# A change to a kernel

A Trainium2 kernel in raw Bass. Each change is traced through the code before it is run; then its result is given, and at the end why.

## The inputs

From the reference program:

~~~python
kernel_name = 'mk_recurrent_d1_jaxref_r4_ee35cf'
_drawn_inputs = setup_inputs
def setup_inputs(seed: int=0):
    np.random.seed(seed)
    _w = jnp.asarray
    def _L0_attn_setup():
        import jax, jax.numpy as jnp
        import numpy as np
        N_HEADS = 16
        ROPE_BASE = 10000.0
        def _rope(x):
            B, L, H, Dh = x.shape
            half = Dh // 2
            inv_freq = 1.0 / ROPE_BASE ** (jnp.arange(0, half, dtype=jnp.float32) / half)
            ang = jnp.arange(L, dtype=jnp.float32)[:, None] * inv_freq[None, :]
            cos = jnp.concatenate([jnp.cos(ang), jnp.cos(ang)], axis=-1).astype(x.dtype)
            sin = jnp.concatenate([jnp.sin(ang), jnp.sin(ang)], axis=-1).astype(x.dtype)
            cos = cos[None, :, None, :]
            sin = sin[None, :, None, :]
            x1, x2 = (x[..., :half], x[..., half:])
            rot = jnp.concatenate([-x2, x1], axis=-1)
            return x * cos + rot * sin
        key = jax.random.key(seed)
        k1, k2, k3 = jax.random.split(key, 3)
        B, L, D = (2, 512, 256)
        x = jax.random.normal(k1, (B, L, D), dtype=jnp.float32)
        w_qkv = jax.random.normal(k2, (3 * D, D), dtype=jnp.float32) * D ** (-0.5)
        w_out = jax.random.normal(k3, (D, D), dtype=jnp.float32) * D ** (-0.5)
        return {'x': x, 'w_qkv': w_qkv, 'w_out': w_out}
    _L0_attn_in = _L0_attn_setup()
    def _L0_ffn_setup():
        import jax, jax.numpy as jnp
        import numpy as np
        B, S, H, E, D = (4, 1024, 256, 8, 64)
        key = jax.random.key(seed)
        k0, k1, k2, k3, k4 = jax.random.split(key, 5)
        scale_h = 1.0 / np.sqrt(H)
        scale_d = 1.0 / np.sqrt(D)
        return {'x': jax.random.normal(k0, (B, S, H), dtype=jnp.float32), 'gate_w': jax.random.normal(k1, (E, H), dtype=jnp.float32) * scale_h, 'wg': jax.random.normal(k2, (E, H, D), dtype=jnp.float32) * scale_h, 'wu': jax.random.normal(k3, (E, H, D), dtype=jnp.float32) * scale_h, 'wd': jax.random.normal(k4, (E, D, H), dtype=jnp.float32) * scale_d}
    _L0_ffn_in = _L0_ffn_setup()
    _d = {'L0_attn_x': _L0_attn_in['x'], 'L0_attn_w_qkv': _L0_attn_in['w_qkv'], 'L0_attn_w_out': _L0_attn_in['w_out'], 'L0_ffn_gate_w': _L0_ffn_in['gate_w'], 'L0_ffn_wg': _L0_ffn_in['wg'], 'L0_ffn_wu': _L0_ffn_in['wu'], 'L0_ffn_wd': _L0_ffn_in['wd']}
    _x0 = _d['L0_attn_x']
    _d['L0_attn_x'] = jax.random.normal(jax.random.fold_in(jax.random.key(seed), 1), (2, 2048, 256), dtype=_x0.dtype)
    del _x0
    return _d
def setup_inputs(seed=0):
    import zlib
    import numpy as np
    out = dict(_drawn_inputs(seed))
    spreads = {}
    factors = {}
    for name, (base, spread) in spreads.items():
        noise = np.random.default_rng([zlib.crc32(name.encode()), seed]).standard_normal(out[name].shape)
        drawn = base * np.exp(spread * noise) if base else spread * noise
        out[name] = jnp.asarray(drawn.astype(out[name].dtype))
    for name, factor in factors.items():
        out[name] = (out[name] * factor).astype(out[name].dtype)
    return out
~~~

## The kernel

This version passes the check below. Parts that the changes do not touch are left out, as marked.

~~~python
import concourse.bass as bass
from concourse import mybir
from contextlib import ExitStack
def layer_kernel(nc, x_in, w_in, wout_in, wg_in, wu_in, wd_in, rope_in, ident_in, rank_in, out):
    F32, BF16 = mybir.dt.float32, mybir.dt.bfloat16
    ALU, ACT, AX = mybir.AluOpType, mybir.ActivationFunctionType, mybir.AxisListType
    B, L, D = 2, 2048, 256
    H, DH = 16, 16
    E, DE = 8, 64
    P = 128
    NT = B * L // P
    GT = 4
    NG = NT // GT
    W = GT * P
    KC = D // P
    NX = 4
    EC = E * DE // P
    QK = 2 * D
    VG = D + E
    NPART = 3
    QPARTS = (0, 0, 0, 1, 1, 1, 2)
    KPARTS = (0, 1, 2, 0, 1, 2, 0)
    KR = DH * len(QPARTS)
    KS = KR + NPART
    NM = NPART * 2 * KC
    HM = NM // 2
    NH = B * H
    KB = L // P
    QT = L // W
    SCALE = DH ** -0.5
    EPS = 1e-5
    STORES = QT + 1
    LOADS = 7
# ... lines 34 to 36 left out
    with ctx:
        def sb(name, shape, dt=F32):
            return ctx.enter_context(nc.sbuf_tensor(name, shape, dt))
        def sem(name):
            return ctx.enter_context(nc.semaphore(name))
        parts_d = nc.dram_tensor("parts_d", (NPART, 2, D, B * L), BF16, kind="Internal").ap()
        shift_d = nc.dram_tensor("shift_d", (NPART, NH * L), BF16, kind="Internal").ap()
        onum_d = nc.dram_tensor("onum_d", (B, D, L), F32, kind="Internal").ap()
        orec_d = nc.dram_tensor("orec_d", (B, H, L), F32, kind="Internal").ap()
# ... lines 46 to 62 left out
        ARENA = 21504
# ... lines 64 to 111 left out
        ps = ctx.enter_context(nc.psum_tensor("ps", [P, 8, 512], F32))
        def bank_b(i):
            return ps[:, i, :].bitcast(BF16)
# ... lines 115 to 124 left out
        qkv_out = sem("qkv_out")
        rope_done = sem("rope_done")
        pt_done = sem("pt_done")
        pt_out = sem("pt_out")
        parts_stored = sem("parts_stored")
        hit_ready = sem("hit_ready")
        choice_ready = sem("choice_ready")
        g_done = sem("g_done")
        mask_done = sem("mask_done")
        u_done = sem("u_done")
        relu_done = sem("relu_done")
        masked = sem("masked")
        squared = sem("squared")
        inter_ready = sem("inter_ready")
        wd_done = sem("wd_done")
        ey_ready = sem("ey_ready")
        gate_ready = sem("gate_ready")
# ... lines 142 to 144 left out
        a_reduced = [sem(f"a_reduced{i}") for i in range(2)]
# ... lines 146 to 151 left out
        exp_done = [sem(f"exp_done{i}") for i in range(2)]
        pv_done = [sem(f"pv_done{i}") for i in range(2)]
        v_staged = [sem(f"v_staged{i}") for i in range(2)]
        o_out = [sem(f"o_out{i}") for i in range(2)]
        o_stored = [sem(f"o_stored{i}") for i in range(2)]
# ... lines 157 to 161 left out
        NW = 8
        NP = NH // 2
        NB2 = KB // 2
        ENDT = KB // 2
        SETUP_STEPS = 8
        block = ctx.enter_context(nc.Block())
        def stack_loads(eng, b, h, s, done, shift_row=None):
            for qk, stack, order in ((0, qst, QPARTS), (1, kst, KPARTS)):
                for i in range(2):
                    dst = stack[s][3 * DH * i:3 * DH * (i + 1), :]
                    if qk == 0:
                        src = parts_d[order[3 * i], qk, bass.ds(h * DH, DH), bass.ds(b * L, L)]
                        src = src.unsqueeze(0).to_broadcast([3, DH, L])
                    else:
                        src = parts_d[:, qk, bass.ds(h * DH, DH), bass.ds(b * L, L)]
                    eng.dma_start(dst, src).then_inc(done, 16)
                src = parts_d[order[6], qk, bass.ds(h * DH, DH), bass.ds(b * L, L)]
                eng.dma_start(stack[s][6 * DH:7 * DH, :], src).then_inc(done, 16)
            if shift_row is not None:
                eng.dma_start(qst[s][KR:KS, :], shift_d[:, bass.ds(shift_row, L)]).then_inc(done, 16)
        @block.sync
        def _(sp):
            n = NT // NX
            for i in range(NX):
                sp.dma_start(x_sb[:, i * n:(i + 1) * n, :], x_v[:, i * n:(i + 1) * n, :]).then_inc(x_loaded[i], 16)
            with sp.Fori(0, NG) as g:
                sp.wait_ge(pt_out, g * (2 * GT) + 2 * GT)
                sp.dma_start(parts_d.rearrange("a k (c p) t -> p (a k c) t", p=P)[:, :, bass.ds(g * W, W)],
                             pst).then_inc(parts_stored, 16)
            sp.wait_ge(parts_stored, 16 * NG)
            sp.wait_ge(gate_ready, 2 * NG)
            sp.wait_ge(consts_ready, 2)
            def a_pair(b, j, s, pi):
                stack_loads(sp, b, j * 2 + s, s, a_loaded[s])
            for s in range(2):
                a_pair(0, 0, s, 0)
            with sp.Fori(1, H // 2) as j:
                for s in range(2):
                    sp.wait_ge(a_scored, (j * 2 + s - 1) * KB)
                    a_pair(0, j, s, j)
            with sp.Fori(0, H // 2) as j:
                for s in range(2):
                    sp.wait_ge(a_scored, (j * 2 + s + H - 1) * KB)
                    a_pair(1, j, s, j)
            sp.wait_ge(mrow_ready, NPART)
            sp.dma_start(shift_d.rearrange("a (c r q) -> r a c q", r=P, q=P),
                         mrow.rearrange("p a (c q) -> p a c q", q=P)).then_inc(shift_stored, 16)
            sp.wait_ge(shift_stored, 16)
            def load(b, j, s, n):
                stack_loads(sp, b, j * 2 + s, s, loaded[s], shift_row=n * L)
            def store(b, j, s, pi):
                sp.wait_ge(o_out[s], pi + 1)
                h = j * 2 + s
                for c in range(QT):
                    sp.dma_start(onum_d[b, bass.ds(h * DH, DH), c * W:(c + 1) * W],
                                 osb[s][32 * c + 1:32 * c + 1 + DH, :]).then_inc(o_stored[s], 16)
                sp.dma_start(orec_d[b, bass.ds(h, 1), :].rearrange("d (c t) -> (d c) t", c=QT),
                             orc[s][0:P:32, :]).then_inc(o_stored[s], 16)
            for s in range(2):
                load(0, 0, s, s)
            with sp.Fori(1, H // 2) as j:
                for s in range(2):
                    sp.wait_ge(scored_half[1], j * (2 * KB) + (s - 1) * KB)
                    load(0, j, s, j * 2 + s)
                    store(0, j - 1, s, j - 1)
            for s in range(2):
                sp.wait_ge(scored_half[1], H * KB + (s - 1) * KB)
                load(1, 0, s, H + s)
                store(0, H // 2 - 1, s, H // 2 - 1)
            with sp.Fori(1, H // 2) as j:
                for s in range(2):
                    sp.wait_ge(scored_half[1], j * (2 * KB) + (H + s - 1) * KB)
                    load(1, j, s, j * 2 + s + H)
                    store(1, j - 1, s, j + (H // 2 - 1))
            for s in range(2):
                store(1, H // 2 - 1, s, NP - 1)
            for s in range(2):
                sp.wait_ge(o_stored[s], 16 * STORES * NP)
            def end_load(b):
                for c in range(KC):
                    sp.dma_start(onum[:, c, :], onum_d[b, c * P:(c + 1) * P, :]).then_inc(end_loaded, 16)
                    src = orec_d[b, c * P // DH:(c + 1) * P // DH, :].unsqueeze(1).to_broadcast([P // DH, DH, L])
                    sp.dma_start(orec[:, c, :], src).then_inc(end_loaded, 16)
            end_load(0)
            sp.wait_ge(proj_done, ENDT)
            end_load(1)
        @block.scalar
        def _(act):
            for dst, src in ((ident, ident_in), (w_sb, w_in), (wg_sb, wg_in), (wu_sb, wu_in), (rope, rope_in),
                             (rank, rank_in), (wd_sb, wd_in), (wo_sb, wout_in)):
                act.dma_start(dst[:], src).then_inc(weights_loaded, 16)
            act.wait_ge(var_ready, 1)
            nc.scalar.activation(tmp[:, 3, :], tmp[:, 2, :], ACT.Sqrt).then_inc(std_ready, 1)
            def xt_copy(n, s):
                for i in range(2):
                    act.wait_ge(xt_done, n * 2 + (i + 1))
                    nc.scalar.copy(xnT[s][:, :, i * 2 * P:(i + 1) * 2 * P],
                                   ps[:, 6 + i, :].rearrange("p (k t) -> p k t", k=KC)).then_inc(xt_out, 1)
            def group(n, s, has_next):
                if True:
                    act.wait_ge(rope_done, n * GT)
                    act.wait_ge(hit_ready, n)
                for j in range(GT):
                    o = 2 * (j % 2)
                    act.wait_ge(qkv_done, n * GT + (j + 1))
                    nc.scalar.copy(qk_s[j], ps[:, o, :])
                    nc.scalar.activation(qk_q[j], ps[:, o, :], ACT.Square)
                    nc.scalar.copy(v_sb[:, bass.ds(n * GT + j, 1), :], ps[:, o + 1, 0:D].unsqueeze(1))
                    nc.scalar.copy(logit[:, j, :], ps[:, o + 1, D:VG]).then_inc(qkv_out, 1)
                if has_next:
                    xt_copy(n + 1, 1 - s)
                for c in range(EC):
                    act.wait_ge(g_done, n * EC + (c + 1))
                    act.wait_ge(masked, n * EC + max(c - 1, 0))
                    nc.scalar.activation(hid[c % 2], ps[:, 2 * (c % 2), :], ACT.Relu).then_inc(relu_done, 1)
                    for i in range(2):
                        if c == 0 and i == 0:
                            act.wait_ge(parts_stored, n * 16)
                        act.wait_ge(pt_done, (n * GT + c) * 2 + i + 1)
                        nc.scalar.copy(pst[:, i * HM:(i + 1) * HM, c * P:(c + 1) * P],
                                       bank_b(5)[:, 0:HM * P].rearrange("p (m t) -> p m t", m=HM)).then_inc(pt_out, 1)
                        if i == 0:
                            act.wait_ge(masked, n * EC + (c + 1))
                            act.wait_ge(inter_ready, n * EC + max(c - 1, 0))
                            nc.scalar.activation(hid_q[c % 2], hid_m[c % 2], ACT.Square).then_inc(squared, 1)
                for i in range(2):
                    act.wait_ge(gate_ready, n * 2)
                    act.wait_ge(wd_done, n * 2 + (i + 1))
                    nc.scalar.activation(ey[i], ps[:, 6 + i, :].rearrange("p (t d) -> p t d", d=D), ACT.Exp,
                                         scale=-1.0).then_inc(ey_ready, 1)
            xt_copy(0, 0)
            with act.Fori(0, NG // 2 - 1) as gp:
                for s in range(2):
                    group(gp * 2 + s, s, True)
            group(NG - 2, 0, True)
            group(NG - 1, 1, False)
            with act.Fori(0, NP) as pi:
                for s in range(2):
                    for kb in range(KB):
                        g = pi * (2 * KB) + (s * KB + kb)
                        act.wait_ge(pv_done[kb % 2], pi * KB + (s * NB2 + kb // 2))
                        for u in range(2):
                            act.wait_ge(scored_half[u], g + 1)
                            nc.scalar.activation(prob[kb % 2][:, 2 * u * W:2 * (u + 1) * W].rearrange(
                                "p (a t) -> p a t", a=2), ps[:, 2 * u:2 * u + 2, :], ACT.Exp,
                                scale=SCALE).then_inc(exp_done[u], 1)
            for b in range(B):
                for i in range(ENDT):
                    n = b * ENDT + i
                    act.wait_ge(res_ready[i % 2], n // 2 + 1)
                    act.dma_start(out_v[:, 2 * n:2 * n + 2, :], res[i % 2]).then_inc(res_stored[i % 2], 16)
            for i in range(2):
                act.wait_ge(res_stored[i], 16 * B * ENDT // 2)
        @block.vector
        def _(dve):
            base, count = [0], [0]
            def link(ins):
                count[0] += 1
                ins.then_inc(dve_step, 1)
                dve.wait_ge(dve_step, base[0] + count[0])
            def memset_ones():
                for s in range(2):
                    nc.vector.memset(vst[s], 1.0)
                    nc.vector.memset(kst[s][96:KS, :], 1.0).then_inc(consts_ready, 1)
            for i in range(NX):
                dve.wait_ge(x_loaded[i], 16)
                with dve.Fori(0, NT // NX) as t:
                    nc.vector.bn_stats(stats[:, bass.ds(t + i * (NT // NX), 1), :],
                                       x_sb[:, bass.ds(t + i * (NT // NX), 1), :]).then_inc(stats_done, 1)
            dve.wait_ge(stats_done, NT)
            link(nc.vector.tensor_tensor(mean[:], stats[:, :, 1], stats[:, :, 4], ALU.add))
            link(nc.vector.tensor_scalar(mean[:], mean[:], 0.5, None, ALU.mult))
# ... lines 334 to 343 left out
            def norm(n, s, first=False):
                if not first:
                    dve.wait_ge(xt_done, n * 2 - 2)
                for j in range(GT):
                    t = bass.ds(n * GT + j, 1)
                    ins = nc.vector.tensor_scalar(xn[s][:, j, :], x_sb[:, t, :], mean[:, t], rstd[:, t],
                                                  ALU.subtract, ALU.mult)
                ins.then_inc(xn_ready, 1)
            def rotate(n, j):
                t = n * GT + j
                tab = rope[:, bass.ds(t, 1), :]
                hd = DH // 2
                dve.wait_ge(qkv_out, t + 1)
                dve.wait_ge(rope_done, t)
                q2 = qk_s[j].rearrange("p (h d) -> p h d", d=hd)
                q4 = qk_s[j].rearrange("p (h a d) -> p h a d", a=2, d=hd)
                b4 = rb.rearrange("p (h a d) -> p h a d", a=2, d=hd)
# ... lines 361 to 365 left out
                                             tab[:, :, hd:2 * hd].to_broadcast([P, QK // DH, hd]), ALU.mult))
                link(nc.vector.tensor_tensor(rq, ra, rb, ALU.add))
                if j < 2:
                    dve.wait_ge(pt_done, n * (2 * GT))
                else:
                    dve.wait_ge(pt_done, t * 2 - 2)
                part = parts[j % 2]
                link(nc.vector.tensor_copy(part[:, 0, :], rq))
                link(nc.vector.tensor_tensor(ra, rq, part[:, 0, :], ALU.subtract))
                link(nc.vector.tensor_copy(part[:, 1, :], ra))
                nc.vector.tensor_tensor(part[:, 2, :], ra, part[:, 1, :], ALU.subtract).then_inc(rope_done, 1)
            def route(n):
                dve.wait_ge(qkv_out, n * GT + GT)
                dve.wait_ge(hit_ready, n)
                full = [P, GT, E]
                link(nc.vector.tensor_reduce(best, logit, AX.X, ALU.max))
                link(nc.vector.tensor_tensor(hit, logit, best.unsqueeze(2).to_broadcast(full), ALU.is_equal))
                link(nc.vector.tensor_tensor(hit, hit, rank[:].unsqueeze(1).to_broadcast(full), ALU.mult))
                link(nc.vector.tensor_reduce(best, hit, AX.X, ALU.max))
                dve.wait_ge(choice_ready, n)
                nc.vector.tensor_tensor(won, hit, best.unsqueeze(2).to_broadcast(full),
                                        ALU.is_equal).then_inc(hit_ready, 1)
            def expert(n, c):
                m = n * EC + c
                dve.wait_ge(relu_done, m + 1)
                dve.wait_ge(mask_done, m + 1)
                dve.wait_ge(squared, n * EC + max(c - 1, 0))
                nc.vector.tensor_tensor(hid_m[c % 2], hid[c % 2], ps[:, 4, :], ALU.mult).then_inc(masked, 1)
                dve.wait_ge(squared, m + 1)
                dve.wait_ge(u_done, m + 1)
                if c == 0:
                    dve.wait_ge(wd_done, n * 2)
                nc.vector.tensor_tensor(inter[:, c, :], hid_q[c % 2], ps[:, 1 + 2 * (c % 2), :],
                                        ALU.mult).then_inc(inter_ready, 1)
            def silu(n):
                for i in range(2):
                    dve.wait_ge(ey_ready, n * 2 + (i + 1))
                    link(nc.vector.tensor_scalar(ey[i], ey[i], 1.0, None, ALU.add))
                    link(nc.vector.reciprocal(ey[i], ey[i]))
                    nc.vector.tensor_tensor(gate[:, bass.ds(n * GT + 2 * i, 2), :],
                                            ps[:, 6 + i, :].rearrange("p (t d) -> p t d", d=D), ey[i],
                                            ALU.mult).then_inc(gate_ready, 1)
            STEPS = 4 * 5 + 4 + 4
            def group(n, s, has_next):
                rotate(n, 0)
                if has_next:
                    norm(n + 1, 1 - s)
                rotate(n, 1)
                route(n)
                expert(n, 0)
                rotate(n, 2)
                expert(n, 1)
                rotate(n, 3)
                expert(n, 2)
                expert(n, 3)
                silu(n)
            assert count[0] == SETUP_STEPS
            norm(0, 0, first=True)
            with dve.Fori(0, NG // 2 - 1) as gp:
# ... lines 425 to 427 left out
                assert count[0] == 2 * STEPS
            base[0], count[0] = SETUP_STEPS + (NG - 2) * STEPS, 0
            group(NG - 2, 0, True)
            group(NG - 1, 1, False)
            dve.wait_ge(parts_stored, 16 * NG)
            memset_ones()
            with dve.Fori(0, NP) as pi:
                for s in range(2):
                    for t in range(KB):
                        m = pi * (2 * KB) + (s * KB + t)
                        dve.wait_ge(a_scored, m + 1)
                        o = 4 * (t % 2)
                        nc.vector.tensor_reduce(negm[:, bass.ds(m, 1)], ps[:, o:o + 4, :], AX.XY, ALU.max,
                                                negate=True).then_inc(a_reduced[t % 2], 1)
            for i in range(2):
                dve.wait_ge(a_reduced[i], NH * NB2)
            link(nc.vector.tensor_copy(mpart[:, 0, :], negm[:]))
            link(nc.vector.tensor_tensor(mres, negm[:], mpart[:, 0, :], ALU.subtract))
            link(nc.vector.tensor_copy(mpart[:, 1, :], mres))
            nc.vector.tensor_tensor(mpart[:, 2, :], mres, mpart[:, 1, :], ALU.subtract).then_inc(mparts_ready, 1)
            for a in range(NPART):
                dve.wait_ge(mt_done, a + 1)
                nc.vector.tensor_copy(mrow[:, a, :], bank_b(a)[:, 0:NH * KB]).then_inc(mrow_ready, 1)
            with dve.Fori(0, NP) as pi:
                for s in range(2):
                    dve.wait_ge(pv_done[1], pi * KB + (s + 1) * NB2)
                    dve.wait_ge(o_stored[s], pi * (16 * STORES))
                    nc.vector.tensor_copy(osb[s], ps[:, 4 + s, :])
                    for c in range(QT):
                        ins = nc.vector.reciprocal(orc[s][32 * c:32 * c + 1, :], ps[32 * c:32 * c + 1, 4 + s, :])
                    ins.then_inc(o_out[s], 1)
            base[0], count[0] = base[0] + count[0], 0
            for b in range(B):
# ... lines 461 to 473 left out
                                            ALU.add).then_inc(res_ready[i % 2], 1)
        @block.gpsimd
        def _(pool):
            with pool.Fori(0, NG) as n:
                pool.wait_ge(hit_ready, n + 1)
                pool.wait_ge(mask_done, n * EC)
                many = won.unsqueeze(3).to_broadcast([P, GT, E, DE])
                nc.gpsimd.tensor_tensor(choice, many, many, ALU.mult).then_inc(choice_ready, 1)
            def stage(b, j, s, pi):
                pool.wait_ge(o_out[s], pi)
                h = j * 2 + s
                pool.wait_ge(consts_ready, 2)
                nc.gpsimd.tensor_copy(vst[s][:, :, 1:1 + DH],
                                      v_sb[:, b * KB:(b + 1) * KB, bass.ds(h * DH, DH)]).then_inc(v_staged[s], 1)
            pool.wait_ge(consts_ready, 2)
            for b in range(B):
                with pool.Fori(0, H // 2) as j:
                    for s in range(2):
                        stage(b, j, s, j + b * (H // 2))
        @block.tensor
        def _(pe):
            pe.wait_ge(weights_loaded, 16 * NW)
            pe.wait_ge(dve_step, SETUP_STEPS)
            def transpose_x(n, s):
                pe.wait_ge(xn_ready, n + 1)
                for j in range(GT):
                    for k in range(KC):
                        last = nc.tensor.transpose(ps[:, 6 + j // 2, (2 * k + j % 2) * P:(2 * k + j % 2 + 1) * P],
                                                   xn[s][:, j, k * P:(k + 1) * P], ident[:])
                    if j % 2:
                        last.then_inc(xt_done, 1)
            def group(n, s, has_next):
                pe.wait_ge(xt_out, n * 2 + 2)
                for j in range(GT):
                    o = 2 * (j % 2)
                    if j < 2:
                        pe.wait_ge(inter_ready, n * EC)
                    else:
                        pe.wait_ge(qkv_out, n * GT + j - 1)
                    for k in range(KC):
                        xt = xnT[s][:, k, j * P:(j + 1) * P]
                        nc.tensor.matmul(ps[:, o, :], xt, w_sb[:, k, 0:QK], start=(k == 0), stop=(k == KC - 1))
                        last = nc.tensor.matmul(ps[:, o + 1, 0:VG], xt, w_sb[:, k, QK:QK + VG],
                                                start=(k == 0), stop=(k == KC - 1))
                    last.then_inc(qkv_done, 1)
                pe.wait_ge(gate_ready, n * 2)
                if has_next:
                    transpose_x(n + 1, 1 - s)
                for c in range(EC):
                    m = n * EC + c
                    o = 2 * (c % 2)
                    if c < 2:
                        pe.wait_ge(qkv_out, n * GT + (c + 3))
                    else:
                        pe.wait_ge(inter_ready, m - 1)
                    for k in range(KC):
                        last = nc.tensor.matmul(ps[:, o, :], wg_sb[:, k, c * P:(c + 1) * P], xnT[s][:, k, :],
                                                start=(k == 0), stop=(k == KC - 1))
                    last.then_inc(g_done, 1)
                    if c == 0:
                        pe.wait_ge(choice_ready, n + 1)
                    pe.wait_ge(masked, m)
                    for j in range(GT):
                        last = nc.tensor.matmul(ps[:, 4, j * P:(j + 1) * P],
                                                choice[:, j, :, :].rearrange("p e d -> p (e d)")[:, c * P:(c + 1) * P],
                                                ident_b[:], start=True, stop=True)
                    last.then_inc(mask_done, 1)
                    for i in range(2):
                        if i == 0:
                            pe.wait_ge(rope_done, m + 1)
                        else:
                            for k in range(KC):
                                last = nc.tensor.matmul(ps[:, o + 1, :], wu_sb[:, k, c * P:(c + 1) * P],
                                                        xnT[s][:, k, :], start=(k == 0), stop=(k == KC - 1))
                            last.then_inc(u_done, 1)
                        pe.wait_ge(pt_out, m * 2 + i)
                        for q in range(HM):
                            a, kc = divmod(i * HM + q, 2 * KC)
                            last = nc.tensor.transpose(bank_b(5)[:, q * P:(q + 1) * P],
                                                       parts[c % 2][:, a, kc * P:(kc + 1) * P], ident_b[:])
                        last.then_inc(pt_done, 1)
                pe.wait_ge(inter_ready, n * EC + EC)
                if has_next:
                    pe.wait_ge(xt_out, n * 2 + 4)
                for j in range(GT):
                    for c in range(EC):
                        last = nc.tensor.matmul(ps[:, 6 + j // 2, (j % 2) * D:(j % 2 + 1) * D],
                                                inter[:, c, j * P:(j + 1) * P], wd_sb[:, c, :],
                                                start=(c == 0), stop=(c == EC - 1))
                    if j % 2:
                        last.then_inc(wd_done, 1)
            transpose_x(0, 0)
            with pe.Fori(0, NG // 2 - 1) as gp:
                for s in range(2):
                    group(gp * 2 + s, s, True)
            group(NG - 2, 0, True)
            group(NG - 1, 1, False)
            pe.wait_ge(pt_out, 2 * NT)
            pe.wait_ge(gate_ready, 2 * NG)
            with pe.Fori(0, NP) as pi:
                for s in range(2):
                    pe.wait_ge(a_loaded[s], pi * (16 * (LOADS - 1)) + 16 * (LOADS - 1))
                    for t in range(KB):
                        pe.wait_ge(a_reduced[t % 2], pi * KB + (s * NB2 + t // 2))
                        for c in range(QT):
                            last = nc.tensor.matmul(ps[:, 4 * (t % 2) + c, :], qst[s][0:KR, t * P:(t + 1) * P],
                                                    kst[s][0:KR, c * W:(c + 1) * W], start=True, stop=True)
                        last.then_inc(a_scored, 1)
            pe.wait_ge(mparts_ready, 1)
            for a in range(NPART):
                for c in range(NH * KB // P):
                    last = nc.tensor.transpose(bank_b(a)[:, c * P:(c + 1) * P], mpart[:, a, c * P:(c + 1) * P],
                                               ident_b[:])
                last.then_inc(mt_done, 1)
            pe.wait_ge(mrow_ready, NPART)
            def score(s, kb, g):
                for u in range(2):
                    pe.wait_ge(exp_done[u], g)
                    for c in (2 * u, 2 * u + 1):
                        last = nc.tensor.matmul(ps[:, c, :], kst[s][0:KS, kb * P:(kb + 1) * P],
                                                qst[s][0:KS, c * W:(c + 1) * W], start=True, stop=True)
                    last.then_inc(scored_half[u], 1)
            def pair(pi, last_pair):
                for s in range(2):
                    for kb in range(KB):
# ... lines 599 to 601 left out
                        elif s == 0:
                            pe.wait_ge(loaded[1], (pi + 1) * (16 * LOADS))
                            score(1, 0, g + 1)
                        elif not last_pair:
                            pe.wait_ge(loaded[0], (pi + 2) * (16 * LOADS))
                            score(0, 0, g + 1)
                        if kb == 0:
                            pe.wait_ge(v_staged[s], pi + 1)
                            pe.wait_ge(o_out[s], pi)
                        for c in range(QT):
                            if c % 2 == 0:
                                pe.wait_ge(exp_done[c // 2], g + 1)
                            last = nc.tensor.matmul(ps[32 * c:32 * (c + 1), 4 + s, :], vst[s][:, kb, :],
                                                    prob[kb % 2][:, c * W:(c + 1) * W],
                                                    start=(kb == 0), stop=(kb == KB - 1))
                        last.then_inc(pv_done[kb % 2], 1)
            pe.wait_ge(loaded[0], 16 * LOADS)
            score(0, 0, 0)
# ... lines 620 to 634 left out
def kernel(L0_attn_x, L0_attn_w_qkv, L0_attn_w_out, L0_ffn_gate_w, L0_ffn_wg, L0_ffn_wu, L0_ffn_wd):
# ... lines 636 to 639 left out
    def rows(a):
        return np.ascontiguousarray(a.reshape(-1, 128, a.shape[-1]).transpose(1, 0, 2))
# ... lines 642 to 647 left out
    arrays = {
# ... lines 649 to 654 left out
        "rope": np.tile(rows(table), (1, x.shape[0], 1)),
        "ident": np.eye(128, dtype=np.float32),
        "rank": np.tile(np.arange(e, 0, -1, dtype=np.float32), (128, 1)),
# ... lines 658 to 660 left out
    for name, a in arrays.items():
        feed[f"in_{name}"] = a
        args.append(nc.dram_tensor(f"in_{name}", a.shape, mybir.dt.from_np(a.dtype), kind="ExternalInput").ap())
    args.append(nc.dram_tensor("out", x.shape, mybir.dt.float32, kind="ExternalOutput").ap())
# ... lines 665 to 668 left out
~~~

## The check

Each version is built for the chip and then run in the instruction-level simulator with its race detector on. The run must end, and the outputs must be finite and agree with the reference within bounds. A version can fail by a data race, a semaphore race, a deadlock, NaN or inf, wrong values, a read of memory that it has not written, or a refusal by the build. The simulator fills memory that was never written with NaN and refuses most reads of bytes that still belong to an earlier tile.

## Change 1, to the kernel above

~~~diff
--- before.py
+++ after.py
@@ -164,6 +164,11 @@
         NB2 = KB // 2
         ENDT = KB // 2
         SETUP_STEPS = 8
+        from_one = [rope_done, hit_ready, masked, parts_stored, squared, inter_ready, gate_ready, pt_done, qkv_out,
+                    pt_out, wd_done, mask_done, *pv_done, *exp_done, *o_out, *o_stored, *a_reduced]
+        counters_set = sem("counters_set")
+        def past(n):
+            return n + 1
         block = ctx.enter_context(nc.Block())
         def stack_loads(eng, b, h, s, done, shift_row=None):
             for qk, stack, order in ((0, qst, QPARTS), (1, kst, KPARTS)):
@@ -184,12 +189,13 @@
             n = NT // NX
             for i in range(NX):
                 sp.dma_start(x_sb[:, i * n:(i + 1) * n, :], x_v[:, i * n:(i + 1) * n, :]).then_inc(x_loaded[i], 16)
+            sp.wait_ge(counters_set, 1)
             with sp.Fori(0, NG) as g:
-                sp.wait_ge(pt_out, g * (2 * GT) + 2 * GT)
+                sp.wait_ge(pt_out, past(g * (2 * GT) + 2 * GT))
                 sp.dma_start(parts_d.rearrange("a k (c p) t -> p (a k c) t", p=P)[:, :, bass.ds(g * W, W)],
                              pst).then_inc(parts_stored, 16)
-            sp.wait_ge(parts_stored, 16 * NG)
-            sp.wait_ge(gate_ready, 2 * NG)
+            sp.wait_ge(parts_stored, past(16 * NG))
+            sp.wait_ge(gate_ready, past(2 * NG))
             sp.wait_ge(consts_ready, 2)
             def a_pair(b, j, s, pi):
                 stack_loads(sp, b, j * 2 + s, s, a_loaded[s])
@@ -210,7 +216,7 @@
             def load(b, j, s, n):
                 stack_loads(sp, b, j * 2 + s, s, loaded[s], shift_row=n * L)
             def store(b, j, s, pi):
-                sp.wait_ge(o_out[s], pi + 1)
+                sp.wait_ge(o_out[s], past(pi + 1))
                 h = j * 2 + s
                 for c in range(QT):
                     sp.dma_start(onum_d[b, bass.ds(h * DH, DH), c * W:(c + 1) * W],
@@ -236,7 +242,7 @@
             for s in range(2):
                 store(1, H // 2 - 1, s, NP - 1)
             for s in range(2):
-                sp.wait_ge(o_stored[s], 16 * STORES * NP)
+                sp.wait_ge(o_stored[s], past(16 * STORES * NP))
             def end_load(b):
                 for c in range(KC):
                     sp.dma_start(onum[:, c, :], onum_d[b, c * P:(c + 1) * P, :]).then_inc(end_loaded, 16)
@@ -250,6 +256,7 @@
             for dst, src in ((ident, ident_in), (w_sb, w_in), (wg_sb, wg_in), (wu_sb, wu_in), (rope, rope_in),
                              (rank, rank_in), (wd_sb, wd_in), (wo_sb, wout_in)):
                 act.dma_start(dst[:], src).then_inc(weights_loaded, 16)
+            act.wait_ge(counters_set, 1)
             act.wait_ge(var_ready, 1)
             nc.scalar.activation(tmp[:, 3, :], tmp[:, 2, :], ACT.Sqrt).then_inc(std_ready, 1)
             def xt_copy(n, s):
@@ -259,8 +266,8 @@
                                    ps[:, 6 + i, :].rearrange("p (k t) -> p k t", k=KC)).then_inc(xt_out, 1)
             def group(n, s, has_next):
                 if True:
-                    act.wait_ge(rope_done, n * GT)
-                    act.wait_ge(hit_ready, n)
+                    act.wait_ge(rope_done, past(n * GT))
+                    act.wait_ge(hit_ready, past(n))
                 for j in range(GT):
                     o = 2 * (j % 2)
                     act.wait_ge(qkv_done, n * GT + (j + 1))
@@ -272,21 +279,21 @@
                     xt_copy(n + 1, 1 - s)
                 for c in range(EC):
                     act.wait_ge(g_done, n * EC + (c + 1))
-                    act.wait_ge(masked, n * EC + max(c - 1, 0))
+                    act.wait_ge(masked, past(n * EC + max(c - 1, 0)))
                     nc.scalar.activation(hid[c % 2], ps[:, 2 * (c % 2), :], ACT.Relu).then_inc(relu_done, 1)
                     for i in range(2):
                         if c == 0 and i == 0:
-                            act.wait_ge(parts_stored, n * 16)
-                        act.wait_ge(pt_done, (n * GT + c) * 2 + i + 1)
+                            act.wait_ge(parts_stored, past(n * 16))
+                        act.wait_ge(pt_done, past((n * GT + c) * 2 + i + 1))
                         nc.scalar.copy(pst[:, i * HM:(i + 1) * HM, c * P:(c + 1) * P],
                                        bank_b(5)[:, 0:HM * P].rearrange("p (m t) -> p m t", m=HM)).then_inc(pt_out, 1)
                         if i == 0:
-                            act.wait_ge(masked, n * EC + (c + 1))
-                            act.wait_ge(inter_ready, n * EC + max(c - 1, 0))
+                            act.wait_ge(masked, past(n * EC + (c + 1)))
+                            act.wait_ge(inter_ready, past(n * EC + max(c - 1, 0)))
                             nc.scalar.activation(hid_q[c % 2], hid_m[c % 2], ACT.Square).then_inc(squared, 1)
                 for i in range(2):
-                    act.wait_ge(gate_ready, n * 2)
-                    act.wait_ge(wd_done, n * 2 + (i + 1))
+                    act.wait_ge(gate_ready, past(n * 2))
+                    act.wait_ge(wd_done, past(n * 2 + (i + 1)))
                     nc.scalar.activation(ey[i], ps[:, 6 + i, :].rearrange("p (t d) -> p t d", d=D), ACT.Exp,
                                          scale=-1.0).then_inc(ey_ready, 1)
             xt_copy(0, 0)
@@ -299,7 +306,7 @@
                 for s in range(2):
                     for kb in range(KB):
                         g = pi * (2 * KB) + (s * KB + kb)
-                        act.wait_ge(pv_done[kb % 2], pi * KB + (s * NB2 + kb // 2))
+                        act.wait_ge(pv_done[kb % 2], past(pi * KB + (s * NB2 + kb // 2)))
                         for u in range(2):
                             act.wait_ge(scored_half[u], g + 1)
                             nc.scalar.activation(prob[kb % 2][:, 2 * u * W:2 * (u + 1) * W].rearrange(
@@ -323,6 +330,7 @@
                 for s in range(2):
                     nc.vector.memset(vst[s], 1.0)
                     nc.vector.memset(kst[s][96:KS, :], 1.0).then_inc(consts_ready, 1)
+            dve.wait_ge(counters_set, 1)
             for i in range(NX):
                 dve.wait_ge(x_loaded[i], 16)
                 with dve.Fori(0, NT // NX) as t:
@@ -353,8 +361,8 @@
                 t = n * GT + j
                 tab = rope[:, bass.ds(t, 1), :]
                 hd = DH // 2
-                dve.wait_ge(qkv_out, t + 1)
-                dve.wait_ge(rope_done, t)
+                dve.wait_ge(qkv_out, past(t + 1))
+                dve.wait_ge(rope_done, past(t))
                 q2 = qk_s[j].rearrange("p (h d) -> p h d", d=hd)
                 q4 = qk_s[j].rearrange("p (h a d) -> p h a d", a=2, d=hd)
                 b4 = rb.rearrange("p (h a d) -> p h a d", a=2, d=hd)
@@ -366,17 +374,17 @@
                                              tab[:, :, hd:2 * hd].to_broadcast([P, QK // DH, hd]), ALU.mult))
                 link(nc.vector.tensor_tensor(rq, ra, rb, ALU.add))
                 if j < 2:
-                    dve.wait_ge(pt_done, n * (2 * GT))
+                    dve.wait_ge(pt_done, past(n * (2 * GT)))
                 else:
-                    dve.wait_ge(pt_done, t * 2 - 2)
+                    dve.wait_ge(pt_done, past(t * 2 - 2))
                 part = parts[j % 2]
                 link(nc.vector.tensor_copy(part[:, 0, :], rq))
                 link(nc.vector.tensor_tensor(ra, rq, part[:, 0, :], ALU.subtract))
                 link(nc.vector.tensor_copy(part[:, 1, :], ra))
                 nc.vector.tensor_tensor(part[:, 2, :], ra, part[:, 1, :], ALU.subtract).then_inc(rope_done, 1)
             def route(n):
-                dve.wait_ge(qkv_out, n * GT + GT)
-                dve.wait_ge(hit_ready, n)
+                dve.wait_ge(qkv_out, past(n * GT + GT))
+                dve.wait_ge(hit_ready, past(n))
                 full = [P, GT, E]
                 link(nc.vector.tensor_reduce(best, logit, AX.X, ALU.max))
                 link(nc.vector.tensor_tensor(hit, logit, best.unsqueeze(2).to_broadcast(full), ALU.is_equal))
@@ -388,13 +396,13 @@
             def expert(n, c):
                 m = n * EC + c
                 dve.wait_ge(relu_done, m + 1)
-                dve.wait_ge(mask_done, m + 1)
-                dve.wait_ge(squared, n * EC + max(c - 1, 0))
+                dve.wait_ge(mask_done, past(m + 1))
+                dve.wait_ge(squared, past(n * EC + max(c - 1, 0)))
                 nc.vector.tensor_tensor(hid_m[c % 2], hid[c % 2], ps[:, 4, :], ALU.mult).then_inc(masked, 1)
-                dve.wait_ge(squared, m + 1)
+                dve.wait_ge(squared, past(m + 1))
                 dve.wait_ge(u_done, m + 1)
                 if c == 0:
-                    dve.wait_ge(wd_done, n * 2)
+                    dve.wait_ge(wd_done, past(n * 2))
                 nc.vector.tensor_tensor(inter[:, c, :], hid_q[c % 2], ps[:, 1 + 2 * (c % 2), :],
                                         ALU.mult).then_inc(inter_ready, 1)
             def silu(n):
@@ -429,7 +437,7 @@
             base[0], count[0] = SETUP_STEPS + (NG - 2) * STEPS, 0
             group(NG - 2, 0, True)
             group(NG - 1, 1, False)
-            dve.wait_ge(parts_stored, 16 * NG)
+            dve.wait_ge(parts_stored, past(16 * NG))
             memset_ones()
             with dve.Fori(0, NP) as pi:
                 for s in range(2):
@@ -440,7 +448,7 @@
                         nc.vector.tensor_reduce(negm[:, bass.ds(m, 1)], ps[:, o:o + 4, :], AX.XY, ALU.max,
                                                 negate=True).then_inc(a_reduced[t % 2], 1)
             for i in range(2):
-                dve.wait_ge(a_reduced[i], NH * NB2)
+                dve.wait_ge(a_reduced[i], past(NH * NB2))
             link(nc.vector.tensor_copy(mpart[:, 0, :], negm[:]))
             link(nc.vector.tensor_tensor(mres, negm[:], mpart[:, 0, :], ALU.subtract))
             link(nc.vector.tensor_copy(mpart[:, 1, :], mres))
@@ -450,8 +458,8 @@
                 nc.vector.tensor_copy(mrow[:, a, :], bank_b(a)[:, 0:NH * KB]).then_inc(mrow_ready, 1)
             with dve.Fori(0, NP) as pi:
                 for s in range(2):
-                    dve.wait_ge(pv_done[1], pi * KB + (s + 1) * NB2)
-                    dve.wait_ge(o_stored[s], pi * (16 * STORES))
+                    dve.wait_ge(pv_done[1], past(pi * KB + (s + 1) * NB2))
+                    dve.wait_ge(o_stored[s], past(pi * (16 * STORES)))
                     nc.vector.tensor_copy(osb[s], ps[:, 4 + s, :])
                     for c in range(QT):
                         ins = nc.vector.reciprocal(orc[s][32 * c:32 * c + 1, :], ps[32 * c:32 * c + 1, 4 + s, :])
@@ -474,13 +482,16 @@
                                             ALU.add).then_inc(res_ready[i % 2], 1)
         @block.gpsimd
         def _(pool):
+            for counter in from_one:
+                pool.sem_inc(counter, 1)
+            pool.sem_inc(counters_set, 1)
             with pool.Fori(0, NG) as n:
-                pool.wait_ge(hit_ready, n + 1)
-                pool.wait_ge(mask_done, n * EC)
+                pool.wait_ge(hit_ready, past(n + 1))
+                pool.wait_ge(mask_done, past(n * EC))
                 many = won.unsqueeze(3).to_broadcast([P, GT, E, DE])
                 nc.gpsimd.tensor_tensor(choice, many, many, ALU.mult).then_inc(choice_ready, 1)
             def stage(b, j, s, pi):
-                pool.wait_ge(o_out[s], pi)
+                pool.wait_ge(o_out[s], past(pi))
                 h = j * 2 + s
                 pool.wait_ge(consts_ready, 2)
                 nc.gpsimd.tensor_copy(vst[s][:, :, 1:1 + DH],
@@ -492,6 +503,7 @@
                         stage(b, j, s, j + b * (H // 2))
         @block.tensor
         def _(pe):
+            pe.wait_ge(counters_set, 1)
             pe.wait_ge(weights_loaded, 16 * NW)
             pe.wait_ge(dve_step, SETUP_STEPS)
             def transpose_x(n, s):
@@ -507,32 +519,32 @@
                 for j in range(GT):
                     o = 2 * (j % 2)
                     if j < 2:
-                        pe.wait_ge(inter_ready, n * EC)
+                        pe.wait_ge(inter_ready, past(n * EC))
                     else:
-                        pe.wait_ge(qkv_out, n * GT + j - 1)
+                        pe.wait_ge(qkv_out, past(n * GT + j - 1))
                     for k in range(KC):
                         xt = xnT[s][:, k, j * P:(j + 1) * P]
                         nc.tensor.matmul(ps[:, o, :], xt, w_sb[:, k, 0:QK], start=(k == 0), stop=(k == KC - 1))
                         last = nc.tensor.matmul(ps[:, o + 1, 0:VG], xt, w_sb[:, k, QK:QK + VG],
                                                 start=(k == 0), stop=(k == KC - 1))
                     last.then_inc(qkv_done, 1)
-                pe.wait_ge(gate_ready, n * 2)
+                pe.wait_ge(gate_ready, past(n * 2))
                 if has_next:
                     transpose_x(n + 1, 1 - s)
                 for c in range(EC):
                     m = n * EC + c
                     o = 2 * (c % 2)
                     if c < 2:
-                        pe.wait_ge(qkv_out, n * GT + (c + 3))
+                        pe.wait_ge(qkv_out, past(n * GT + (c + 3)))
                     else:
-                        pe.wait_ge(inter_ready, m - 1)
+                        pe.wait_ge(inter_ready, past(m - 1))
                     for k in range(KC):
                         last = nc.tensor.matmul(ps[:, o, :], wg_sb[:, k, c * P:(c + 1) * P], xnT[s][:, k, :],
                                                 start=(k == 0), stop=(k == KC - 1))
                     last.then_inc(g_done, 1)
                     if c == 0:
                         pe.wait_ge(choice_ready, n + 1)
-                    pe.wait_ge(masked, m)
+                    pe.wait_ge(masked, past(m))
                     for j in range(GT):
                         last = nc.tensor.matmul(ps[:, 4, j * P:(j + 1) * P],
                                                 choice[:, j, :, :].rearrange("p e d -> p (e d)")[:, c * P:(c + 1) * P],
@@ -540,19 +552,19 @@
                     last.then_inc(mask_done, 1)
                     for i in range(2):
                         if i == 0:
-                            pe.wait_ge(rope_done, m + 1)
+                            pe.wait_ge(rope_done, past(m + 1))
                         else:
                             for k in range(KC):
                                 last = nc.tensor.matmul(ps[:, o + 1, :], wu_sb[:, k, c * P:(c + 1) * P],
                                                         xnT[s][:, k, :], start=(k == 0), stop=(k == KC - 1))
                             last.then_inc(u_done, 1)
-                        pe.wait_ge(pt_out, m * 2 + i)
+                        pe.wait_ge(pt_out, past(m * 2 + i))
                         for q in range(HM):
                             a, kc = divmod(i * HM + q, 2 * KC)
                             last = nc.tensor.transpose(bank_b(5)[:, q * P:(q + 1) * P],
                                                        parts[c % 2][:, a, kc * P:(kc + 1) * P], ident_b[:])
                         last.then_inc(pt_done, 1)
-                pe.wait_ge(inter_ready, n * EC + EC)
+                pe.wait_ge(inter_ready, past(n * EC + EC))
                 if has_next:
                     pe.wait_ge(xt_out, n * 2 + 4)
                 for j in range(GT):
@@ -568,13 +580,13 @@
                     group(gp * 2 + s, s, True)
             group(NG - 2, 0, True)
             group(NG - 1, 1, False)
-            pe.wait_ge(pt_out, 2 * NT)
-            pe.wait_ge(gate_ready, 2 * NG)
+            pe.wait_ge(pt_out, past(2 * NT))
+            pe.wait_ge(gate_ready, past(2 * NG))
             with pe.Fori(0, NP) as pi:
                 for s in range(2):
                     pe.wait_ge(a_loaded[s], pi * (16 * (LOADS - 1)) + 16 * (LOADS - 1))
                     for t in range(KB):
-                        pe.wait_ge(a_reduced[t % 2], pi * KB + (s * NB2 + t // 2))
+                        pe.wait_ge(a_reduced[t % 2], past(pi * KB + (s * NB2 + t // 2)))
                         for c in range(QT):
                             last = nc.tensor.matmul(ps[:, 4 * (t % 2) + c, :], qst[s][0:KR, t * P:(t + 1) * P],
                                                     kst[s][0:KR, c * W:(c + 1) * W], start=True, stop=True)
@@ -588,7 +600,7 @@
             pe.wait_ge(mrow_ready, NPART)
             def score(s, kb, g):
                 for u in range(2):
-                    pe.wait_ge(exp_done[u], g)
+                    pe.wait_ge(exp_done[u], past(g))
                     for c in (2 * u, 2 * u + 1):
                         last = nc.tensor.matmul(ps[:, c, :], kst[s][0:KS, kb * P:(kb + 1) * P],
                                                 qst[s][0:KS, c * W:(c + 1) * W], start=True, stop=True)
@@ -607,10 +619,10 @@
                             score(0, 0, g + 1)
                         if kb == 0:
                             pe.wait_ge(v_staged[s], pi + 1)
-                            pe.wait_ge(o_out[s], pi)
+                            pe.wait_ge(o_out[s], past(pi))
                         for c in range(QT):
                             if c % 2 == 0:
-                                pe.wait_ge(exp_done[c // 2], g + 1)
+                                pe.wait_ge(exp_done[c // 2], past(g + 1))
                             last = nc.tensor.matmul(ps[32 * c:32 * (c + 1), 4 + s, :], vst[s][:, kb, :],
                                                     prob[kb % 2][:, c * W:(c + 1) * W],
                                                     start=(kb == 0), stop=(kb == KB - 1))
~~~

### Trace

1. The hunks, in order.
 - Setup: list `from_one` (rope_done, hit_ready, masked, parts_stored, squared, inter_ready, gate_ready, pt_done, qkv_out, pt_out, wd_done, mask_done, both members of pv_done, exp_done, o_out, o_stored, a_reduced), semaphore `counters_set`, and `past(n) = n + 1`.
 - sync: a wait on `counters_set` before the store loop; `past` on pt_out, parts_stored, gate_ready, o_out, o_stored.
 - scalar: a wait on `counters_set` after the weight loads; `past` on rope_done, hit_ready, masked, parts_stored, pt_done, inter_ready, gate_ready, wd_done, pv_done.
 - vector: a wait on `counters_set` first; `past` on qkv_out, rope_done, pt_done, hit_ready, mask_done, squared, wd_done, parts_stored, a_reduced, pv_done, o_stored.
 - gpsimd: `sem_inc(counter, 1)` over the list, then `sem_inc(counters_set, 1)`; `past` on hit_ready, mask_done, o_out.
 - tensor: a wait on `counters_set` first; `past` on inter_ready, qkv_out, gate_ready, masked, rope_done, pt_out, a_reduced, exp_done, o_out.
 No buffer, bank, shape or operand changes.

2. Names. The twelve single semaphores and the five pairs in `from_one` are all created in printed lines above the list: 12 + 10 = 22 counters. `counters_set` is one more semaphore against the 256 in the core, of which some are reserved. `past` is defined in the enclosing function before any engine body uses it. In loops it adds 1 to an index expression, as `g + 1` already does.

3. Can an engine increment a listed counter before gpsimd has raised it? scalar's first listed increment is qkv_out in `group`, after `act.wait_ge(counters_set, 1)`; its earlier DMAs touch only weights_loaded. vector waits before its first instruction. tensor waits before its first. sync issues only x_loaded DMAs before its wait. gpsimd's own loop increments choice_ready, which is not listed. The raises and the `counters_set` increment stand in that order on one sequencer with no datapath work among them, so each bias precedes every real increment.

4. Could gpsimd block before it raises `counters_set`? Its first 23 actions contain no wait, so the other four engines are released without any cycle. The first wait after them is `past(n + 1)` = 2 on hit_ready at n = 0: bias 1 plus `route(0)`'s increment. `route(0)` needs qkv_out ≥ 5 = 1 + 4, which scalar's four copies supply. No closed circle.

5. Is any printed wait left at its old value? By counter:
 - rope_done: scalar, `rotate`, tensor, all converted.
 - hit_ready: scalar, `route`, gpsimd, converted.
 - masked: scalar twice, tensor `m`, converted.
 - squared: twice in `expert`, converted.
 - inter_ready: scalar; tensor at n * EC, m - 1 and n * EC + EC, converted.
 - gate_ready: sync, scalar, tensor twice, converted.
 - pt_done: scalar, both arms in `rotate`. pt_out: sync, tensor m * 2 + i and 2 * NT. Converted.
 - qkv_out: `rotate`, `route`, tensor n * GT + j - 1 and n * GT + (c + 3), converted.
 - wd_done: scalar, `expert`. mask_done: `expert`, gpsimd. Converted.
 - parts_stored: sync, scalar, vector, converted.
 - a_reduced: vector end, tensor. exp_done: `score`, `pair`. pv_done: scalar, vector. o_out: sync, gpsimd, tensor. o_stored: sync, vector. Converted.
 No printed wait is stale.

6. Is any unlisted counter wrapped? choice_ready stays at `n` in `route` and `n + 1` on tensor; xt_out, xt_done, g_done, u_done, relu_done, qkv_done, ey_ready, v_staged, scored_half, a_scored and loaded keep their values and are not raised. Every `past` found in step 1 names a listed counter, so none asks for one increment too many.

7. Values by hand. Group 0: tensor's inter_ready wait is 1, met by the bias alone as 0 was met before. At n = 3, c = 2, m = 14: inter_ready ≥ 14, that is 13 products plus bias. Last m = 31: pt_out ≥ 64 for i = 1, i.e. 63 copies plus bias. Final 2 * NT: 65 against 64 + 1.
 Attention: a_reduced last wait 32 * 8 + 1 = 257, reached by 256 reductions plus 1. exp_done last g = 511: wait 513 against 512 + 1. o_out final store: past(16) = 17. All thresholds keep their meaning.

8. DMA counters. `parts_stored` and `o_stored[s]` now hold 1 at first DMA use. The Trainium skill's DMA page advises a dedicated semaphore that is 0 at first DMA use, with waits at multiples of 16; this departs from it. Is the value arithmetic harmed? parts_stored: scalar at n = 1 waits 17 = 1 + 16, reachable only after all sixteen units of store 0. Store 1 waits pt_out ≥ 17, whose copies come after that wait, so no second store can fill the count. At the end 129 = 1 + 128.

9. o_stored: five DMAs of 16 per pair, 80. vector at pi = 1 waits 81 and stores of pair 1 wait for o_out ≥ 3, set after it; only the five of pair 0 can fill it. Final wait 16 * 5 * 16 + 1 = 1281. A full set is still needed each time. Whether the build or simulator objects to an off-multiple DMA counter, the skill does not say beyond that advice; it remains the one open risk.

10. Different increments meeting one wait: a wait of 1 is met by the bias alone, which precedes every producer. Higher waits have the same remaining producers as before, one engine or one queue per counter. The bias cannot stand in for a producer, since step 5 shows each threshold raised with it.

11. Left-out lines: those in `pair`, in vector's end section and after `score(0, 0, 0)` on tensor cannot be checked for a listed wait; no hunk alters them. Visible flow orders the end section through o_stored and end_loaded, and tensor's own exp_done waits reach 513.

12. Weighing: the shift is uniform over all printed waits, the biases are ordered by `counters_set`, and no cycle arises. The riskiest new access is the count on `o_stored`, closed arithmetically by `past(16 * STORES * NP)`. The residual doubt is the DMA counters beginning at 1. The forecast is a pass.

Verdict before the run: it passes the check (chance of passing: 68 in 100).

### Result

The version passed the check.

## Why change 1 passed

A near version failed with a semaphore race:

~~~text
SemaphoreRace: Activation (I-644) increments semaphore 113:qkv_out from 2 to 3 and is not ordered after DVE (I-1487)'s wait for it >= 2, which can be met by Pool (I-2836) (incremented it to 1) and also by this update: on hardware the wait may pass after either.
~~~

From that version to this one:

~~~diff
--- before.py
+++ after.py
@@ -167,4 +167,5 @@
         from_one = [rope_done, hit_ready, masked, parts_stored, squared, inter_ready, gate_ready, pt_done, qkv_out,
                     pt_out, wd_done, mask_done, *pv_done, *exp_done, *o_out, *o_stored, *a_reduced]
+        counters_set = sem("counters_set")
         def past(n):
             return n + 1
@@ -189,4 +190,5 @@
             for i in range(NX):
                 sp.dma_start(x_sb[:, i * n:(i + 1) * n, :], x_v[:, i * n:(i + 1) * n, :]).then_inc(x_loaded[i], 16)
+            sp.wait_ge(counters_set, 1)
             with sp.Fori(0, NG) as g:
                 sp.wait_ge(pt_out, past(g * (2 * GT) + 2 * GT))
@@ -255,4 +257,5 @@
                              (rank, rank_in), (wd_sb, wd_in), (wo_sb, wout_in)):
                 act.dma_start(dst[:], src).then_inc(weights_loaded, 16)
+            act.wait_ge(counters_set, 1)
             act.wait_ge(var_ready, 1)
             nc.scalar.activation(tmp[:, 3, :], tmp[:, 2, :], ACT.Sqrt).then_inc(std_ready, 1)
@@ -328,4 +331,5 @@
                     nc.vector.memset(vst[s], 1.0)
                     nc.vector.memset(kst[s][96:KS, :], 1.0).then_inc(consts_ready, 1)
+            dve.wait_ge(counters_set, 1)
             for i in range(NX):
                 dve.wait_ge(x_loaded[i], 16)
@@ -481,4 +485,5 @@
             for counter in from_one:
                 pool.sem_inc(counter, 1)
+            pool.sem_inc(counters_set, 1)
             with pool.Fori(0, NG) as n:
                 pool.wait_ge(hit_ready, past(n + 1))
@@ -499,4 +504,5 @@
         @block.tensor
         def _(pe):
+            pe.wait_ge(counters_set, 1)
             pe.wait_ge(weights_loaded, 16 * NW)
             pe.wait_ge(dve_step, SETUP_STEPS)
~~~

The whole change rests on one order: gpsimd's bias on each listed counter lands before any real increment of it. Without any such order a threshold raised by `past` can be reached without the bias.

The near version lacked `counters_set`, and its message shows the effect on `qkv_out`. DVE waits for >= 2; among its printed waits on `qkv_out` only `dve.wait_ge(qkv_out, past(t + 1))` at t = 0, in the first `rotate`, has that value. Pool's bias plus scalar's first copy give 2, but so do scalar's first two increments without Pool. Scalar's group 0 waits for `rope_done` and `hit_ready` to reach 1 can be met by Pool's raises, but `from_one` lists both before `qkv_out`, so they do not show that `qkv_out` has its bias. No wait ordered scalar's update from 2 to 3 after the raise of `qkv_out` or after DVE's wait. The rule, from the message: a wait that different increments can meet is a race when an increment that it did not count is ordered neither after the wait nor after the increments that it counted, even if the run happened to take the bias first.

Here gpsimd raises all 22 counters and then executes `pool.sem_inc(counters_set, 1)`. Scalar's `act.wait_ge(counters_set, 1)` stands before its first `qkv_out` increment, so only bias plus first copy can make 2. Vector, tensor and sync carry the same wait before their first increments of listed counters. Gpsimd reaches its increment without waiting, so no cycle arises.

The printed waits on listed counters are all raised by one, and no unlisted counter is wrapped.

The trace in hindsight. The forecast was right. Step 3 decided it: scalar's first listed increment "is qkv_out in `group`, after `act.wait_ge(counters_set, 1)`", which is the order the near version lacked. Step 10 adds that the bias "precedes every producer". Step 12 ranked `o_stored` as riskiest, while the near run broke on the start-up order of `qkv_out`.

The recount agrees: 22 counters, 23 gpsimd actions, and thresholds 17, 81, 129, 257, 513 and 1281.

The result settles that this check accepts `parts_stored` and `o_stored` starting at 1. The Trainium skill's DMA page says a DMA semaphore must be 0 at first DMA use; a chip run is not run, so that stays open. Step 11 rested on left-out lines.

To carry over. When a semaphore is given a starting increment by one engine and its waits are raised to match, check that every increment that a raised wait does not count is ordered after that wait or after the increments that it counts, the starting one included; shifted thresholds alone do not give that order.
